# A change to a kernel

A Trainium2 kernel in raw Bass. Each change is traced through the code before it is run; then its result is given, and at the end why.

## The inputs

From the reference program:

~~~python
kernel_name = 'mk_gnn_resnorm_d4_gnn_r16_836a42'
~~~

The reference program's inputs, by name, type and shape:

~~~text
x: float32 [6250, 128]
src: int32 [100000]
dst: int32 [100000]
edge_attr_10: float32 [100000, 10]
edge_attr_4: float32 [100000, 4]
node_vec1: float32 [6250, 1]
L0_gnn_W_sc0: float32 [32, 32]
L0_gnn_W_sc1: float32 [32, 32]
L0_gnn_W_l10: float32 [32, 32]
L0_gnn_W_l11: float32 [32, 32]
L0_gnn_W_l20: float32 [64, 32]
L0_gnn_W_l21: float32 [64, 32]
L0_gnn_W_fc1: float32 [10, 100]
L0_gnn_W_fc2: float32 [100, 128]
L1_gnn_W_msg: float32 [128, 128]
L1_gnn_b_msg: float32 [128]
L1_gnn_W_att: float32 [256, 1]
L1_gnn_b_att: float32 [1]
L1_gnn_W_ih: float32 [384, 128]
L1_gnn_b_ih: float32 [384]
L1_gnn_W_hh: float32 [384, 128]
L1_gnn_b_hh: float32 [384]
L1_gnn_gamma: float32 [128]
L1_gnn_beta: float32 [128]
L2_gnn_W0: float32 [128, 128]
L2_gnn_b0: float32 [128]
L2_gnn_cw0: float32 [4]
L2_gnn_cb0: float32 [1]
L2_gnn_a0: float32 [1]
L2_gnn_g0: float32 [128]
L2_gnn_be0: float32 [128]
L2_gnn_blank0: float32 [128]
L2_gnn_W1: float32 [128, 128]
L2_gnn_b1: float32 [128]
L2_gnn_cw1: float32 [4]
L2_gnn_cb1: float32 [1]
L2_gnn_a1: float32 [1]
L2_gnn_g1: float32 [128]
L2_gnn_be1: float32 [128]
L2_gnn_blank1: float32 [128]
L3_gnn_enc_W: float32 [128, 128]
L3_gnn_enc_b: float32 [128]
L3_gnn_Wl0: float32 [256, 128]
L3_gnn_bl0: float32 [256]
L3_gnn_Wr0: float32 [256, 128]
L3_gnn_Wl1: float32 [256, 256]
L3_gnn_bl1: float32 [256]
L3_gnn_Wr1: float32 [256, 256]
L3_gnn_Wl2: float32 [256, 256]
L3_gnn_bl2: float32 [256]
L3_gnn_Wr2: float32 [256, 256]
L3_gnn_Wl3: float32 [128, 256]
L3_gnn_bl3: float32 [128]
L3_gnn_Wr3: float32 [128, 256]
L3_gnn_g0: float32 [256]
L3_gnn_b0: float32 [256]
L3_gnn_g1: float32 [256]
L3_gnn_b1: float32 [256]
L3_gnn_g2: float32 [256]
L3_gnn_b2: float32 [256]
L3_gnn_dec_W: float32 [128, 128]
L3_gnn_dec_b: float32 [128]
~~~

## The kernel

This version passes the check below. Parts that the changes do not touch are left out, as marked.

~~~python
import itertools
import math
from contextlib import ExitStack
import concourse.bass as bass
from concourse import mybir
F32 = mybir.dt.float32
I32 = mybir.dt.int32
F16 = mybir.dt.float16
BF16 = mybir.dt.bfloat16
ALU = mybir.AluOpType
ACT = mybir.ActivationFunctionType
DVE_E = mybir.EngineType.DVE
# ... lines 13 to 15 left out
P = 128
# ... lines 17 to 20 left out
GROUP_TILES = 4
RING = 4
GROUPS = 196
EDGE_TILES = -(-N_EDGES // P)
TILES = GROUPS * GROUP_TILES
ITERS = GROUPS // RING
WIN = 128
REGION = 6400
CHUNK = 448
CHUNKS = NP // CHUNK
MUL = 32
HID = 100
BASIS = 10
SLOTS = 4
# ... lines 35 to 37 left out
LOOK = 2
# ... lines 39 to 75 left out
NEAR_RUNS = runs_of(range(GATE_WINDOWS), NEAR_NODES, NEAR_STAGES)
# ... lines 77 to 86 left out
PARTS = 3
# ... lines 88 to 98 left out
BUILD_TURNS = GROUPS - 6
# ... lines 100 to 113 left out
        before = list(itertools.accumulate((WIDTHS[w] - 1 for w in windows), initial=0))
# ... lines 115 to 128 left out
def holds_back(value):
    return not isinstance(value, int) or value > 0
# ... lines 131 to 147 left out
class Scope:
# ... lines 149 to 162 left out
    def sb(self, name, shape, dt=F32):
        return self.stack.enter_context(self.nc.sbuf_tensor(f"{self.name}_{name}", shape, dt))
    def ps(self, name, shape):
        return self.stack.enter_context(self.nc.psum_tensor(f"{self.name}_{name}_ps", shape, F32))
    def sem(self, name):
        self.sems.append(self.nc.alloc_semaphore(f"{self.name}_{name}", self.first + len(self.sems)))
        return self.sems[-1]
    def block(self):
        return self.stack.enter_context(self.nc.Block())
class Gathers:
    def __init__(self, nc, slots):
        self.sems = [nc.alloc_semaphore(f"gathered{k}", 240 + k) for k in range(slots)]
        self.base = [0] * slots
    def count(self, k, tiles):
        return 16 * tiles + self.base[k]
# ... lines 178 to 180 left out
def cols(region, start, width):
    return region[:, bass.ds(start, width)]
class Loads:
    count = 0
# ... lines 185 to 208 left out
def table_phase(nc, name, sources, table, ident, func=None, params=None, rhs=None, row_scale=None, clear=(), loads=None):
    K = len(sources)
    SUB = 7
    W, count = SUB * P, BLOCKS // SUB
    width = K * P if rhs is None else rhs[0].shape[-1]
    with Scope(nc, name) as s:
        stage = s.sb("stage", [P, 2, K, W])
        rows = s.sb("rows", [P, 2, SUB, width])
# ... lines 217 to 225 left out
        def _(act):
            def body(i, c):
                if holds_back(i - 1):
                    act.wait_ge(flipped, i - 1)
                for k in range(K):
                    src = cols(sources[k], i * W, W)
                    if params is None:
                        ins = nc.scalar.activation(stage[:, c, k, :], src, ACT.Identity)
                    else:
                        scale, shift = params[k]
                        ins = nc.scalar.activation(stage[:, c, k, :], src, func, bias=shift, scale=scale)
                ins.then_inc(staged, 1)
# ... lines 238 to 240 left out
            def body(i, c):
                if holds_back(i - 1):
                    pe.wait_ge(evacuated, i - 1)
                pe.wait_ge(staged, i + 1)
                for b in range(SUB):
                    for k in range(K):
                        nodes = stage[:, c, k, b * P:(b + 1) * P]
                        if rhs is None:
                            at = (b * K + k) * P
                            ins = nc.tensor.transpose(turned[:, c, at:at + P], nodes, ident[:])
                        else:
                            ins = nc.tensor.matmul(turned[:, c, b * width:(b + 1) * width], nodes, rhs[k],
                                                   start=(k == 0), stop=(k == K - 1))
                ins.then_inc(flipped, 1)
# ... lines 255 to 257 left out
            def body(i, c):
                if holds_back(i - 1):
                    dve.wait_ge(stored[c], (i - c) * 8)
                dve.wait_ge(flipped, i + 1)
                found = turned[:, c, 0:SUB * width]
                if row_scale is None:
                    ins = nc.vector.tensor_copy(rows[:, c, :, :].rearrange("p b f -> p (b f)"), found)
                else:
                    ins = nc.vector.tensor_tensor(rows[:, c, :, :], found.rearrange("p (b f) -> p b f", f=width),
                                                  cols(row_scale, i * SUB, SUB).unsqueeze(2).broadcast_to([P, SUB, width]),
                                                  ALU.mult)
                ins.then_inc(evacuated, 1)
# ... lines 270 to 274 left out
            def body(i, c):
                sp.wait_ge(evacuated, i + 1)
                sp.dma_start(table[bass.ds(i * W, W), :].rearrange("(b p) f -> p b f", p=P), rows[:, c, :, :])\
                    .then_inc(stored[c], 16)
# ... lines 279 to 281 left out
def first_table_phase(nc, X, table, rhs, row_scale, clear, weight_terms, edge_in, left, parts, terms, edges_loaded, split_stored):
    SUB = 7
    W, count = SUB * P, BLOCKS // SUB
    with Scope(nc, "tab0") as s:
        stage, rows = s.sb("stage", [P, 2, W]), s.sb("rows", [P, 2, SUB, P])
# ... lines 287 to 299 left out
        def _(act):
            def first_term(q):
# ... lines 302 to 304 left out
                nc.scalar.activation(parts[q % 2][:, 0, :], left[q % LEFT], ACT.Copy).then_inc(first_made, 1)
# ... lines 306 to 349 left out
        def _(sp):
# ... lines 351 to 353 left out
            for i in range(max(count, SPLIT)):
                if i < count:
                    sp.wait_ge(evacuated, i + 1)
                    sp.dma_start(table[i * W:(i + 1) * W, :].rearrange("(b p) f -> p b f", p=P), rows[:, i % 2, :, :])\
# ... lines 358 to 378 left out
def split_table_phase(nc, name, sources, table, params, rhs, room, clear=()):
    K, TURNS = len(sources), 4
    width = rhs[0].shape[-1]
    SUB = 4
    chunks = [range(at, min(at + SUB, BLOCKS)) for at in range(0, BLOCKS, SUB)]
    count = len(chunks)
    words = 3 * SUB * PARTS * width // 2
    with Scope(nc, name) as s:
# ... lines 387 to 409 left out
        def _(act):
            def make_stage(i):
# ... lines 412 to 414 left out
                for k in range(K):
                    scale, shift = params[k]
                    ins = nc.scalar.activation(stage[:, i % 3, k, 0:n * P], sources[k][:, at:at + n * P], ACT.Relu,
                                               bias=shift, scale=scale)
# ... lines 419 to 421 left out
            for i in range(count):
# ... lines 423 to 427 left out
                nc.scalar.activation(term(i, 0), found(i), ACT.Copy).then_inc(first_made, 1)
# ... lines 429 to 464 left out
def norm_product_phase(nc, name, X, table, ident, eps, rhs, bias, plus=None, parts=None, rest=None, clear=(),
                       loads=None, room_free=()):
    SUB = 7
    W, count, width = SUB * P, BLOCKS // SUB, rhs.shape[-1]
    with Scope(nc, name) as s:
        stats, mv = s.sb("stats", [P, 2, SUB, 6]), s.sb("mv", [P, 2, SUB, 2])
        sd, rs, nm = s.sb("sd", [P, 2, SUB]), s.sb("rs", [P, 2, SUB]), s.sb("nm", [P, 2, SUB])
        rows = s.sb("rows", [P, 2, SUB, P])
# ... lines 473 to 514 left out
        def _(act):
            def restore(i):
                act.wait_ge(flipped_back, i + 1)
                nc.scalar.activation(X[:, i * W:(i + 1) * W], back[:, 0:W], ACT.Copy).then_inc(restored, 1)
# ... lines 519 to 521 left out
            def normalise(i):
# ... lines 523 to 526 left out
                for b in range(SUB):
                    ins = nc.scalar.activation(rows[:, c, b, :], turned[:, c, b * P:(b + 1) * P], ACT.Identity,
                                               bias=nm[:, c, b:b + 1], scale=rs[:, c, b:b + 1])
# ... lines 530 to 538 left out
        def _(pe):
# ... lines 540 to 549 left out
            def turn_back(i):
# ... lines 551 to 553 left out
                for b in range(SUB):
                    ins = nc.tensor.transpose(back[:, b * P:(b + 1) * P], rows[:, i % 2, b, :], ident[:])
# ... lines 556 to 650 left out
def norm_table_phase(nc, name, X, table, ident, eps, plus=None, normed_by=None, keep=True, clear=(), loads=None):
    SUB = 7
    W = SUB * P
    count = BLOCKS // SUB
    with Scope(nc, name) as s:
# ... lines 656 to 658 left out
        rows = s.sb("rows", [P, 2, SUB, P])
# ... lines 660 to 669 left out
        def _(pool):
            def add(i, c):
                if holds_back(i - 1):
# ... lines 673 to 685 left out
        def _(act):
            def scaled_addend(i, c):
                if holds_back(i - 1):
                    act.wait_ge(staged, i - 1)
                    act.sem_inc(tick_act, 1)
                nc.scalar.activation(addend[:, c, :], cols(plus, i * W, W), ACT.Identity, bias=normed_by[1],
                                     scale=normed_by[0]).then_inc(addend_made, 1)
            def normalise(i, c):
                act.wait_ge(aggregated, i + 1)
                nc.scalar.activation(sd[:, c, :], mv[:, c, :, 1], ACT.Sqrt, bias=eps[:, 0:1]).then_inc(rooted, 1)
                if holds_back(i - 1):
# ... lines 697 to 700 left out
                for b in range(SUB):
                    ins = nc.scalar.activation(rows[:, c, b, :], turned[:, c, b * P:(b + 1) * P], ACT.Identity,
                                               bias=nm[:, c, b:b + 1], scale=rs[:, c, b:b + 1])
                ins.then_inc(normed, 1)
            def body(i, c):
                if normed_by is None:
                    normalise(i, c)
                else:
                    scaled_addend(i, c)
                    if holds_back(i - 1):
                        normalise(i - 2, c)
# ... lines 712 to 715 left out
        def _(pe):
            def turn(i, c):
                if holds_back(i - 1):
# ... lines 719 to 723 left out
            def turn_back(i, c):
                if holds_back(i):
                    pe.wait_ge(restored, i)
                pe.wait_ge(normed, i + 1)
                for b in range(SUB):
                    ins = nc.tensor.transpose(back[:, b * P:(b + 1) * P], rows[:, c, b, :], ident[:])
                ins.then_inc(flipped_back, 1)
            def body(i, c):
                turn(i, c)
                if keep and holds_back(i):
                    turn_back(i - 1, 1 - c)
# ... lines 735 to 739 left out
        def _(dve):
# ... lines 741 to 743 left out
            def body(i, c):
                dve.wait_ge(flipped, i + 1)
                for b in range(SUB):
                    ins = nc.vector.bn_stats(stats[:, c, b, :], turned[:, c, b * P:(b + 1) * P])
                ins.then_inc(counted, 1)
                dve.wait_ge(counted, i + 1)
                dve.sem_inc(tick, 1)
                for b in range(SUB):
                    ins = nc.vector.bn_aggr(mv[:, c, b, :], stats[:, c, b, :])
                ins.then_inc(aggregated, 1)
                dve.wait_ge(rooted, i + 1)
                if holds_back(i - 1):
                    dve.wait_ge(normed, i - 1)
                nc.vector.reciprocal(rs[:, c, :], sd[:, c, :]).then_inc(inverted, 1)
                dve.wait_ge(inverted, i + 1)
                nc.vector.scalar_tensor_tensor(nm[:, c, :], mv[:, c, :, 0], -1.0, rs[:, c, :],
                                               ALU.mult, ALU.mult).then_inc(factored, 1)
                if keep and holds_back(i):
                    restore(i - 1, 1 - c)
# ... lines 763 to 767 left out
        def _(sp):
            if loads is not None:
                loads.issue(sp)
            def body(i, c):
                sp.wait_ge(normed, i + 1)
                sp.dma_start(table[bass.ds(i * W, W), :].rearrange("(b p) f -> p b f", p=P), rows[:, c, :, :])\
                    .then_inc(stored[c], 16)
# ... lines 775 to 777 left out
def batchnorm_params_phase(nc, name, items, stats, eps):
    with Scope(nc, name) as s:
        K = len(items)
        mv, sd, rs, ms = s.sb("mv", [P, K, 2]), s.sb("sd", [P, K]), s.sb("rs", [P, K]), s.sb("ms", [P, K])
        aggregated, rooted, step = s.sem("aggregated"), s.sem("rooted"), s.sem("step")
        block = s.block()
        @block.vector
        def _(dve):
            for k in range(K):
                nc.vector.bn_aggr(mv[:, k, :], stats[k]).then_inc(aggregated, 1)
            for k, (gamma, beta, scale, shift) in enumerate(items):
# ... lines 789 to 791 left out
                nc.vector.tensor_tensor(scale, rs[:, k:k + 1], gamma, ALU.mult).then_inc(step, 1)
                dve.wait_ge(step, 3 * k + 2)
                nc.vector.tensor_tensor(ms[:, k:k + 1], mv[:, k, 0:1], scale, ALU.mult).then_inc(step, 1)
# ... lines 795 to 801 left out
def add_normed_phase(nc, name, out, base, H, scale, shift):
    cuts = [0, NP // 2, NP]
    with Scope(nc, name) as s:
# ... lines 805 to 807 left out
        def _(act):
            for a, b in zip(cuts, cuts[1:]):
                nc.scalar.activation(H[:, a:b], H[:, a:b], ACT.Identity, bias=shift, scale=scale).then_inc(normed, 1)
# ... lines 811 to 815 left out
class TensorMath:
    def __init__(self, nc, T, w, y, y_ea0, ea, y_ea1, w2_y0, dot, prod_a, prod_b):
        by_channel = "p t (c u) -> p t c u"
        self.nc, self.by3, self.w2_y0, self.dot, self.y_ea1 = nc, [P, T, 3, MUL], w2_y0, dot, y_ea1
        self.w = w.rearrange("p (t c u) -> p t c u", c=4, u=MUL)
        self.y, self.y_ea0 = y.rearrange(by_channel, u=MUL), y_ea0.rearrange(by_channel, u=MUL)
        self.a, self.b = prod_a.rearrange(by_channel, u=MUL), prod_b.rearrange(by_channel, u=MUL)
# ... lines 823 to 825 left out
    def y1_times_ea1(self):
        return self.mult(self.y_ea1, self.y[:, :, 1:4, :], self.ea1)
    def y0_weighed(self):
        return self.mult(self.w2_y0, self.w[:, :, 1, :], self.y[:, :, 0, :])
    def dot_first(self):
        return self.nc.vector.tensor_tensor(self.dot[:, :, 0, :], self.y_ea1[:, :, 0, :], self.y_ea1[:, :, 1, :], ALU.add)
    def dot_second(self):
        return self.nc.vector.tensor_tensor(self.dot[:, :, 1, :], self.dot[:, :, 0, :], self.y_ea1[:, :, 2, :], ALU.add)
    def a_scalars(self):
        return self.mult(self.a[:, :, 0, :], self.w[:, :, 0, :], self.y_ea0[:, :, 0, :])
    def a_vectors(self):
        return self.mult(self.a[:, :, 1:4, :], self.w[:, :, 2:3, :].broadcast_to(self.by3), self.y_ea0[:, :, 1:4, :])
# ... lines 838 to 841 left out
class SlotMath:
    def __init__(self, nc, shape, extra, tiles, reaches, rank, slot_in):
        full, self.nc, self.reaches, self.rank, self.slot_in = [*shape, SLOTS], nc, reaches, rank, slot_in
        self.before = tiles(extra["dst_before"])
        self.dst, self.low, self.high = (tiles(extra[k]).unsqueeze(len(shape)).broadcast_to(full)
                                         for k in ("dst", "low", "high"))
    def last(self, ap, a, b):
        return ap[:, :, a:b] if len(ap.shape) == 3 else ap[:, :, :, a:b]
    def reach(self):
        return self.nc.vector.tensor_tensor(self.last(self.reaches, 1, SLOTS + 1), self.before, self.dst, ALU.is_equal)
    def rank_edges(self):
        return self.nc.vector.tensor_tensor(self.rank, self.last(self.reaches, 0, SLOTS),
                                            self.last(self.reaches, 1, SLOTS + 1), ALU.subtract)
    def place_low(self):
        return self.nc.vector.tensor_tensor(self.last(self.slot_in, 0, SLOTS), self.rank, self.low, ALU.mult)
    def place_high(self):
        return self.nc.vector.tensor_tensor(self.last(self.slot_in, SLOTS, 2 * SLOTS), self.rank, self.high, ALU.mult)
def tensor_pass(nc, gathers, name, table, width, idx, rel, iota, bases, aggs, extra):
    A = 2
    with Scope(nc, name) as s:
        rows = s.sb("rows", [P, RING, GROUP_TILES, width])
        hot = s.sb("hot", [P, 2, GROUP_TILES, WIN])
        sums = s.ps("sums", [P, 2, 512])
        gathered = gathers.sems
        hot_made, operands_made = s.sem("hot_made"), s.sem("operands_made")
# ... lines 867 to 877 stand in the diff
        n_acc = A
        build = LateBuild(nc, s, *extra["build"])
        block = s.block()
        @block.sync
        def _(sp):
            sp.wait_ge(extra["split_stored"], 16 * SPLIT)
            stages = list(range(*build.part))
            for i in range(ITERS + 1):
                if i >= 2:
                    sp.wait_ge(hidden_summed, RING * (i - 1))
                if i >= 1:
                    sp.wait_ge(terms_loaded, 16 * PARTS * i)
                wide = min(ROUND_COLS, EDGE_COLS - i * ROUND_COLS)
                for j in range(PARTS):
                    sp.dma_start(edge_terms[j * PARTS * BASIS:(j + 1) * PARTS * BASIS, i % 2, 0:wide],
                                 extra["edge_terms"][:, i * ROUND_COLS:i * ROUND_COLS + wide]).then_inc(terms_loaded, 16)
                for q in list(stages):
                    if build.stage_turn(q, BUILD_TURNS) < RING * (i - 1):
                        build.store(sp, stages.pop(0))
            for q in stages:
                build.store(sp, q)
            sp.wait_ge(build.counted, build.tiles)
            extra["attributes"].issue(sp)
            sp.wait_ge(terms_loaded, 16 * PARTS * (ITERS + 1))
            for c in range(2):
                sp.wait_ge(build.stored[c], 16 * len(range(c, len(build.runs), 2)))
        @block.gpsimd
        def _(pool):
            for q in range(GROUPS):
                h = q % RING
                if holds_back(q - RING + 1):
                    pool.wait_ge(summed, q - RING + 1)
                for t in range(GROUP_TILES):
                    at = q * GROUP_TILES + t
                    nc.gpsimd.indirect_dma_start(
                        rows[:, h, t, :], None, table, bass.IndirectOffsetOnAxis(ap=idx[:, at:at + 1], axis=0)
                    ).then_inc(gathered[h], 16)
        def load_bases(engine, at, count):
            _, values = nc.values_load_multi_w_load_instructions(
                bases[0:1, bass.ds(at, count)], engines=[engine], min_val=0, max_val=N_NODES - 1,
                skip_runtime_bounds_check_because="bases are nodes: 0 to N_NODES - 1")
# ... lines 919 to 948 stand in the diff
                if q >= 1:
                    pe.wait_ge(hidden_made, q)
                if q % RING == 0:
                    pe.wait_ge(terms_loaded, 16 * PARTS * (q // RING + 1))
                nc.tensor.matmul(hidden_ps[0:HID, :], extra["w_terms"],
                                 edge_terms[:, q // RING % 2, q % RING * 512:(q % RING + 1) * 512],
                                 start=True, stop=True).then_inc(hidden_summed, 1)
            def weights(q, r):
                if holds_back(q - 1):
                    pe.wait_ge(operands_made, q - 1)
                pe.wait_ge(hidden_made, q + 1)
                for t in range(GROUP_TILES):
                    ins = nc.tensor.matmul(weight_ps[:, r, t * P:(t + 1) * P], hidden[:, r, t * P:(t + 1) * P],
                                           extra["w_fc2"], start=True, stop=True)
                ins.then_inc(weight_made, 1)
            hidden_layer(0)
            hidden_layer(1)
            weights(0, 0)
            def body(i):
                for h in range(RING):
                    q, r = i * RING + h, h % 2
                    weights(q + 1, (h + 1) % 2)
                    hidden_layer(q + LOOK)
                    for t in build.turns(q, BUILD_TURNS):
                        build.products(pe, t)
                    if holds_back((q - 1) * n_acc):
                        pe.wait_ge(added, (q - 1) * n_acc)
                    pe.wait_ge(operands_made, q + 1)
                    for a, prod in enumerate((prod_a, prod_b)):
                        for t in range(GROUP_TILES):
                            ins = nc.tensor.matmul(sums[:, r, a * WIN:(a + 1) * WIN], prod[:, r, t, :], hot[:, r, t, :],
                                                   start=(t == 0), stop=(t == GROUP_TILES - 1))
                    ins.then_inc(summed, 1)
            for i in range(ITERS):
                body(i)
        @block.vector
        def _(dve):
            def add_up(q, r, start):
                dve.wait_ge(summed, q + 1)
                if holds_back(q * n_acc):
                    dve.wait_ge(added, q * n_acc)
                for a, region in enumerate(aggs):
                    into = cols(region, start, REACHES[q])
                    nc.vector.tensor_tensor(into, into, sums[:, r, a * WIN:a * WIN + REACHES[q]], ALU.add).then_inc(added, 1)
            def operands(i, h):
                q, r = i * RING + h, h % 2
                if holds_back(q - 1):
                    dve.wait_ge(summed, q - 1)
                shape = [P, GROUP_TILES, REACHED[q]]
                if q == 0:
                    dve.wait_ge(emptied, 1)
                nc.vector.tensor_tensor(hot[:, r, :, 0:REACHED[q]], iota[:, 0:REACHED[q]].unsqueeze(1).broadcast_to(shape),
                                        cols(rel, q * GROUP_TILES, GROUP_TILES).unsqueeze(2).broadcast_to(shape),
# ... lines 1002 to 1008 stand in the diff
                if holds_back(q):
                    dve.wait_ge(operands_made, q)
                m.y1_times_ea1().then_inc(step, 1)
                dve.wait_ge(weight_made, q + 1)
# ... lines 1013 to 1019 stand in the diff
                m.b_vectors()
                m.a_vectors()
                dve.wait_ge(dotted, q + 1)
                m.b_scalars().then_inc(operands_made, 1)
            nc.vector.memset(hot[:], 0.0).then_inc(emptied, 1)
            def body(i):
                starts = load_bases(DVE_E, i * RING, RING)
                for h in range(RING):
                    operands(i, h)
                    if not (isinstance(i, int) and i == 0 and h == 0):
                        add_up(i * RING + h - 1, (h - 1) % 2, starts[h])
            for i in range(ITERS):
                body(i)
            add_up(GROUPS - 1, (GROUPS - 1) % 2, load_bases(DVE_E, GROUPS, 1)[0])
            dve.wait_ge(added, GROUPS * n_acc)
    gathers.end_phase([GROUP_TILES * ITERS] * RING)
def gate_pass(nc, gathers, name, table, idx, rel, iota_half, bases, dense, agg, extra):
# ... lines 1037 to 1044 left out
    x, slot_sums, own = extra["x"], extra["slot_sums"], extra["own"]
    with Scope(nc, name) as s:
        rows = s.sb("rows", [P, RING, G, width])
        rel_half, hot_rel_half = s.sb("rel_half", [P, TILES - HOT_TILES], F16), extra["hot_rel"]
# ... lines 1049 to 1051 left out
        slot_in = extra["slot_room"].rearrange("p (r c t s) -> p r c t s", r=2, c=3, t=G)
        at_dense = s.sb("at_dense", [P, SUPER_COLS])
        counts, messages = s.sb("counts", [P, GATE_STREAM, SUPER_COLS], F16), extra["room"].rearrange("p (k f) -> p k f", k=GATE_STREAM)
# ... lines 1055 to 1061 left out
        gathered = gathers.sems
        prepared, filled, hot_made, reached, ranked = (s.sem(n) for n in ("prepared", "filled", "hot_made", "reached", "ranked"))
        sig_emptied = s.sem("sig_emptied")
        at_made, sig_made, operands_made, summed = (s.sem(n) for n in ("at_made", "sig_made", "operands_made", "summed"))
# ... lines 1066 to 1068 left out
        weighed, stepped, dense_added = s.sem("weighed"), s.sem("stepped"), s.sem("dense_added")
# ... lines 1070 to 1094 left out
        def _(pool):
            for j in range(COLD_GROUPS):
# ... lines 1097 to 1099 left out
                for t in range(tiles_of(HOT_GROUPS + j)):
                    at = (HOT_GROUPS + j) * G + t
                    nc.gpsimd.indirect_dma_start(
                        rows[:, h, t, :], None, table, bass.IndirectOffsetOnAxis(ap=idx[:, at:at + 1], axis=0)
                    ).then_inc(gathered[h], 16)
        @block.scalar
        def _(act):
            def gates(n):
# ... lines 1108 to 1112 left out
                if n > 0:
                    act.wait_ge(weighed, n)
# ... lines 1115 to 1125 left out
            def keep_dense():
                act.wait_ge(stepped, BLOCKS)
                nc.scalar.activation(kept, dense_ps[:, 0:SUPER_COLS], ACT.Copy).then_inc(dense_kept, 1)
            for j in range(COLD_GROUPS):
# ... lines 1130 to 1139 left out
                act.wait_ge(gathered[h], gathers.count(h, G * (j // RING) + tiles_of(HOT_GROUPS + j)))
# ... lines 1141 to 1143 left out
                for t in range(G):
                    ins = nc.scalar.activation(hot_sig[:, r, t, 0:reach], at_ps[:, 0:reach], ACT.Sigmoid, bias=rows[:, h, t, P:P + 1])
                ins.then_inc(sig_made, 1)
        @block.tensor
        def _(pe):
            def at_dst(j, base):
# ... lines 1150 to 1154 left out
                nc.tensor.matmul(at_ps[:, 0:reach], extra["w_dst"], cols(x, base, reach),
# ... lines 1156 to 1161 left out
            def at_dense_columns(u):
                if u > 0:
                    pe.wait_ge(weighed, u * BLOCKS)
                for at in range(0, SUPER_COLS, 512):
                    ins = nc.tensor.matmul(gate_ps[:, at:at + 512], extra["w_dst"], cols(x, u * SUPER_COLS + at, 512),
                                           start=True, stop=True)
                ins.then_inc(at_dense_summed, 1)
            def dense_step(n):
# ... lines 1170 to 1172 left out
                pe.wait_ge(weighed, n + 1)
# ... lines 1174 to 1180 left out
            for j in range(COLD_GROUPS):
# ... lines 1182 to 1194 left out
                pe.wait_ge(operands_made, j + 1)
                reach = REACHES[HOT_GROUPS + j]
                for t in range(G):
                    nc.tensor.matmul(sums[:, r, 0:WIN], rows[:, h, t, 0:P], hot_sig[:, r, t, :],
# ... lines 1199 to 1209 left out
        def _(dve):
# ... lines 1211 to 1234 left out
            def slot_operands(j):
# ... lines 1236 to 1244 left out
                fill_slots(SlotMath(nc, [P, 2, G], extra, both, reaches[:, r, 0:2, :, :], rank[:, 0:2, :, :], slot_in[:, r, 0:2, :, :]))
                if j in apart:
                    fill_slots(SlotMath(nc, [P, G], extra, alone, reaches[:, r, 2, :, :], rank[:, 2, :, :], slot_in[:, r, 2, :, :]))
            def weigh(n):
                k = n % GATE_STREAM
                dve.wait_ge(streamed[k], 32 * (n // GATE_STREAM + 1))
                dve.wait_ge(gates_made, n + 1)
                if n >= 2:
                    dve.wait_ge(stepped, n - 1)
                nc.vector.tensor_tensor(weighted[:, n % 2, :], counts[:, k, :], gate_ps[:, 0:SUPER_COLS], ALU.mult).then_inc(weighed, 1)
            def gate_one_hots(j):
# ... lines 1256 to 1259 left out
                nc.vector.tensor_tensor(hot_sig[:, r, :, 0:reach], hot[:, r, :, 0:reach], hot_sig[:, r, :, 0:reach],
                                        ALU.mult).then_inc(operands_made, 1)
# ... lines 1262 to 1289 left out
            nc.vector.tensor_scalar(extra["high"], extra["src"], 7, None, ALU.arith_shift_right)
# ... lines 1291 to 1293 left out
            nc.vector.tensor_scalar(extra["low"], extra["src"], P - 1, None, ALU.bitwise_and).then_inc(prepared, 1)
# ... lines 1295 to 1299 left out
            for j in range(COLD_GROUPS):
                one_hots(j)
                slot_operands(j)
                for n in steps_in[j]:
                    weigh(n)
# ... lines 1305 to 1323 left out
    gathers.end_phase(slot_tiles)
def width_of(tile):
    return next(width for width, end in zip(WIDTHS, HOT_CUTS[1:]) if tile < end)
def sage_pass(nc, gathers, name, table, width, hot_tiles, supers, idx, rel, iota_half, bases, room, aggs, own, inv_count):
    A, G = width // P, GROUP_TILES
    hot_groups = hot_tiles // G
    cold_groups = GROUPS - hot_groups
# ... lines 1331 to 1341 left out
    with Scope(nc, name) as s:
        rows = s.sb("rows", [P, RING, G, PARTS * width], BF16)
# ... lines 1344 to 1361 left out
        gathered = gathers.sems
        halved, hot_made, summed, scaled, added = (s.sem(n) for n in ("halved", "hot_made", "summed", "scaled", "added"))
# ... lines 1364 to 1383 left out
        def _(pool):
            for j in range(cold_groups):
# ... lines 1386 to 1388 left out
                for t in range(tiles_of(hot_groups + j)):
                    at = (hot_groups + j) * G + t
                    nc.gpsimd.indirect_dma_start(
                        rows[:, h, t, :], None, table, bass.IndirectOffsetOnAxis(ap=idx[:, at:at + 1], axis=0)
                    ).then_inc(gathered[h], 16)
        @block.scalar
        def _(act):
            def make_z(i):
# ... lines 1397 to 1399 left out
                for k, source in enumerate(own["sources"]):
# ... lines 1401 to 1404 left out
                    else:
                        scale, shift = own["params"][k]
                        ins = nc.scalar.activation(z_block[:, k, :], cols(source, i * P, P), ACT.Relu,
                                                   bias=shift, scale=scale)
# ... lines 1409 to 1413 left out
        def _(pe):
# ... lines 1415 to 1446 left out
            for j in range(cold_groups):
# ... lines 1448 to 1454 left out
                if j >= 2:
                    pe.wait_ge(scaled, j - 1)
                pe.wait_ge(hot_made, j + 1)
                pe.wait_ge(gathered[h], gathers.count(h, G * (j // RING) + tiles_of(hot_groups + j)))
                reach = REACHES[hot_groups + j]
                for a in range(A):
                    for t in range(G):
                        for part in range(PARTS):
                            at = part * width + a * P
                            ins = nc.tensor.matmul(sums[:, r, a * P:a * P + reach], rows[:, h, t, at:at + P], hot[:, r, t, 0:reach],
# ... lines 1465 to 1467 left out
        def _(dve):
# ... lines 1469 to 1485 left out
            def add_up(j, start):
# ... lines 1487 to 1494 left out
                ins.then_inc(scaled, 1)
                dve.wait_ge(scaled, j + 1)
# ... lines 1497 to 1548 left out
            add_up(cold_groups - 1, load_bases(bases, GROUPS, 1)[0])
# ... lines 1550 to 1554 left out
class Far:
    def __init__(self, nc, sb):
        self.any, self.group = sb("far_any", [1, 1], I32), sb("far_group", [1, WINDOWS], I32)
        self.shift = sb("far_shift", [P, WINDOWS])
        self.gathered = [nc.alloc_semaphore(f"far_gathered{k}", at) for k, at in enumerate((250, 228))]
        self.missed = sb("far_missed", [P, DENSE_TILES], BF16)
        self.beyond = sb("far_beyond", [P, TILES], BF16)
        self.passes, self.gathers = 0, [0, 0]
def prep_phase(nc, rel, bases, offsets, key, low, hot_rel, src_idx, wide_iota, far, inputs, ident, loads, pieces, pieces_loaded,
               last_loads, rooms):
    with Scope(nc, "prep") as s:
# ... lines 1566 to 1581 left out
        count_ps, base_ps, most_ps = s.ps("count", [P, 512]), s.ps("base", [P, 512]), s.ps("most", [1, 512])
        loaded, step, counted, turned = s.sem("loaded"), s.sem("step"), s.sem("counted"), s.sem("turned")
# ... lines 1584 to 1586 left out
        def _(sp):
# ... lines 1588 to 1591 left out
            sp.dma_start(base_bc[:], inputs["bases"][0:1, 1:1 + GROUPS].broadcast_to([P, GROUPS])).then_inc(loaded, 16)
# ... lines 1593 to 1599 left out
            sp.dma_start(reach_bc[:], inputs["reach"].broadcast_to([P, GROUPS])).then_inc(loaded, 16)
# ... lines 1601 to 1708 left out
def far_pass(nc, far, name, kind, table, width, hot_groups, src_dram, rel, iota, bases, aggs, extra):
    tensor, gate, plain = kind == "tensor", kind == "gate", kind == "sum"
    A = 1 if gate else 2 if tensor else width // P
    T, dense_groups = GROUP_TILES, 0 if tensor else hot_groups
    turn = far.passes // 3
    far_gathered, before = far.gathered[turn], far.gathers[turn]
    with Scope(nc, name) as s:
        idx = s.sb("idx", [P, T], I32)
        rows = s.sb("rows", [P, T, PARTS * width], BF16) if plain else s.sb("rows", [P, T, width])
# ... lines 1718 to 1720 left out
        loaded, step, hot_made, summed = s.sem("loaded"), s.sem("step"), s.sem("hot_made"), s.sem("summed")
        done, tick, sp_tick, operands_made = s.sem("done"), s.sem("tick"), s.sem("sp_tick"), s.sem("operands_made")
        targets = [(sums[a], P, aggs[a]) for a in range(A)]
        if tensor:
            edge_in, hidden = s.sb("edge_in", [BASIS, T * P]), s.sb("hidden", [HID, T * P])
            y_ea0, y_ea1 = s.sb("y_ea0", [P, T, P]), s.sb("y_ea1", [P, T, 3, MUL])
            w2_y0, dot = s.sb("w2_y0", [P, T, MUL]), s.sb("dot", [P, T, 2, MUL])
            prod_a, prod_b = s.sb("prod_a", [P, T, P]), s.sb("prod_b", [P, T, P])
            hidden_ps, weight_ps = s.ps("hidden", [P, 512]), s.ps("weight", [P, 512])
            hidden_summed, hidden_made, weight_made = s.sem("hidden_summed"), s.sem("hidden_made"), s.sem("weight_made")
            ea0_made, prepared = s.sem("ea0_made"), s.sem("prepared")
# ... lines 1732 to 1739 left out
        if plain:
            scaled_sums, scaled = s.sb("scaled_sums", [P, A, WIN]), s.sem("scaled")
        block = s.block()
        def windows(eng, body, group=True, start=False):
# ... lines 1744 to 1754 left out
        def _(sp):
            def body(w, g, _, missed):
                sp.wait_ge(done, w)
                sp.sem_inc(sp_tick, 1)
                sp.dma_start(idx[:], cols(src_dram, g * T, T)).then_inc(loaded, 16)
                if tensor:
                    sp.dma_start(edge_in[:], cols(extra["edge_in"], g * (T * P), T * P)).then_inc(loaded, 16)
# ... lines 1762 to 1764 left out
            def body(w, g, _, missed):
                pool.wait_ge(loaded, w * (32 if tensor else 16))
                pool.sem_inc(tick, 1)
                for t in range(T):
                    nc.gpsimd.indirect_dma_start(
                        rows[:, t, :], None, table, bass.IndirectOffsetOnAxis(ap=idx[:, t:t + 1], axis=0)
                    ).then_inc(far_gathered, 16)
            windows(pool, body, group=False)
        @block.scalar
        def _(act):
            if tensor:
                def body(w, g, _, missed):
                    act.wait_ge(hidden_summed, w)
                    nc.scalar.activation(hidden[:], hidden_ps[0:HID, 0:T * P], ACT.Silu,
                                         scale=1.0 / math.sqrt(BASIS)).then_inc(hidden_made, 1)
                    act.wait_ge(far_gathered, w * (16 * T) + before)
                    for t in range(T):
                        ins = nc.scalar.activation(y_ea0[:, t, :], rows[:, t, :], ACT.Copy,
                                                   scale=cols(extra["edge_attr"], g * (T * 4) + t * 4, 1))
                    ins.then_inc(ea0_made, 1)
                windows(act, body)
            if gate:
                def body(w, g, _, missed):
                    act.wait_ge(at_made, w)
                    act.wait_ge(far_gathered, w * (16 * T) + before)
                    for t in range(T):
                        ins = nc.scalar.activation(sig[:, t, :], at_ps[:, 0:WIN], ACT.Sigmoid, bias=rows[:, t, P:P + 1])
                    ins.then_inc(sig_made, 1)
                windows(act, body, group=False)
        @block.tensor
        def _(pe):
            def body(w, g, start, missed):
                if tensor:
# ... lines 1798 to 1804 left out
                    ins.then_inc(weight_made, 1)
# ... lines 1806 to 1812 left out
                else:
                    pe.wait_ge(operands_made, w)
# ... lines 1815 to 1833 left out
        def _(dve):
# ... lines 1835 to 1839 left out
            def body(w, g, start, missed):
# ... lines 1841 to 1855 left out
                if gate:
# ... lines 1857 to 1866 left out
                    nc.vector.tensor_tensor(hot_sig[:], hot[:], sig[:], ALU.mult).then_inc(operands_made, 1)
                if tensor:
# ... lines 1869 to 1873 left out
                    dve.wait_ge(weight_made, w)
# ... lines 1875 to 1879 left out
                    dve.wait_ge(ea0_made, w)
# ... lines 1881 to 1884 left out
                    m.b_scalars().then_inc(operands_made, 1)
                dve.wait_ge(summed, w)
                if plain:
# ... lines 1888 to 1890 left out
                    ins.then_inc(scaled, 1)
                    dve.wait_ge(scaled, w)
# ... lines 1893 to 1900 left out
def tensor_post_phase(nc, X, aggs, lhs, attr_bc, loads):
    with Scope(nc, "tpost") as s:
        acc = s.ps("acc", [P, 2, 512])
        scaled = s.sb("scaled", [P, 2, CHUNK])
        summed, weighed, added = s.sem("summed"), s.sem("weighed"), s.sem("added")
# ... lines 1906 to 1911 left out
        def _(pe):
            def body(i):
                for c in range(2):
                    n = i * 2 + c
                    if holds_back(n - 1):
                        pe.wait_ge(weighed, n - 1)
                    for k, region in enumerate([X] + aggs):
                        ins = nc.tensor.matmul(acc[:, c, 0:CHUNK], lhs[k], cols(region, n * CHUNK, CHUNK),
                                               start=(k == 0), stop=(k == len(aggs)))
                    ins.then_inc(summed, 1)
            looped(pe, CHUNKS // 2, body)
        @block.vector
        def _(dve):
            def body(i):
                for c in range(2):
                    n = i * 2 + c
                    dve.wait_ge(summed, n + 1)
                    if holds_back(n - 1):
                        dve.wait_ge(added, n - 1)
                    nc.vector.tensor_tensor(scaled[:, c, :], acc[:, c, 0:CHUNK], cols(attr_bc, n * CHUNK, CHUNK),
                                            ALU.mult).then_inc(weighed, 1)
                for c in range(2):
                    n = i * 2 + c
                    dve.wait_ge(weighed, n + 1)
                    nc.vector.tensor_tensor(cols(X, n * CHUNK, CHUNK), cols(X, n * CHUNK, CHUNK), scaled[:, c, :],
                                            ALU.add).then_inc(added, 1)
# ... lines 1938 to 1945 left out
        flipped, step = s.sem("flipped"), s.sem("step")
# ... lines 1947 to 1965 left out
def gru_phase(nc, X, agg, H, hidden_r, hidden_n, w, stats):
    W, count = 2 * CHUNK, CHUNKS // 2
    with Scope(nc, "gru") as s:
# ... lines 1969 to 1973 left out
        r_added, r_gated, z_gated, weighed = s.sem("r_added"), s.sem("r_gated"), s.sem("z_gated"), s.sem("weighed")
# ... lines 1975 to 1989 left out
            def body(i, _):
                if holds_back(i):
                    pe.wait_ge(r_added, i)
                products(i, r_ps, [(w["ih"][:, 0:P], agg)]).then_inc(r_summed, 1)
                if holds_back(i):
                    pe.wait_ge(z_gated, i)
                products(i, z_ps, [(w["ih"][:, P:2 * P], agg), (w["hh"][:, P:2 * P], X)]).then_inc(z_summed, 1)
                if holds_back(i):
                    pe.wait_ge(mixed, i)
                products(i, n_ps, [(w["ih"][:, 2 * P:3 * P], agg)]).then_inc(n_summed, 1)
# ... lines 2000 to 2002 left out
            def body(i, c):
                act.wait_ge(r_added, i + 1)
                nc.scalar.activation(r[:, c, :], pre_r[:, c, :], ACT.Sigmoid).then_inc(r_gated, 1)
                if holds_back(i - 1):
                    act.wait_ge(e_made, i - 1)
                act.wait_ge(z_summed, i + 1)
                nc.scalar.activation(chunks(z[:, c, :]), sums(z_ps), ACT.Sigmoid, bias=w["b_z"]).then_inc(z_gated, 1)
                act.wait_ge(mixed, i + 1)
                nc.scalar.activation(n[:, c, :], pre_n[:, c, :], ACT.Tanh, bias=w["b_in"]).then_inc(tanhed, 1)
# ... lines 2012 to 2014 left out
            def body(i, c):
                pool.wait_ge(tanhed, i + 1)
                nc.gpsimd.tensor_tensor(d[:, c, :], cols(X, i * W, W), n[:, c, :], ALU.subtract).then_inc(d_made, 1)
                pool.wait_ge(d_made, i + 1)
                nc.gpsimd.tensor_tensor(e[:, c, :], d[:, c, :], z[:, c, :], ALU.mult).then_inc(e_made, 1)
            looped_pairs(pool, count, body)
        @block.vector
        def _(dve):
# ... lines 2023 to 2029 left out
            def body(i, c):
                dve.wait_ge(r_summed, i + 1)
                if holds_back(i - 1):
                    dve.wait_ge(done, i - 1)
                nc.vector.tensor_tensor(chunks(pre_r[:, c, :]), chunks(cols(hidden_r, i * W, W)), sums(r_ps),
                                        ALU.add).then_inc(r_added, 1)
                dve.wait_ge(r_gated, i + 1)
                nc.vector.tensor_tensor(rh[:, c, :], r[:, c, :], cols(hidden_n, i * W, W), ALU.mult).then_inc(weighed, 1)
                dve.wait_ge(weighed, i + 1)
                dve.wait_ge(n_summed, i + 1)
                nc.vector.tensor_tensor(chunks(pre_n[:, c, :]), chunks(rh[:, c, :]), sums(n_ps),
                                        ALU.add).then_inc(mixed, 1)
                if holds_back(i):
                    finish(i - 1, 1 - c)
# ... lines 2044 to 2062 left out
class LateBuild:
    RINGS = 3
    def __init__(self, nc, s, share, part, key, low, offsets, same, iota, dense, stages, stored, room=None):
# ... lines 2066 to 2077 left out
        self.emptied = s.sem("emptied")
# ... lines 2079 to 2089 left out
    def turns(self, turn, count):
        return [t for t in range(self.tiles) if t * count // self.tiles == turn]
    def ended(self, t):
        return [w - self.first for w in range(self.first, self.end) if HOT_CUTS[w + 1] - 1 == self.start + t]
# ... lines 2094 to 2135 left out
    def evict(self, act, w):
        w, n = w + self.first, len(self.stages)
        q = self.run_of(w)
        first, end, wide = *self.runs[q], WIDTHS[w]
        if w == first and q >= n:
            act.wait_ge(self.stored[q % n], 16 * (q // n))
        act.wait_ge(self.counted, HOT_CUTS[w + 1] - self.start)
        stage = self.staged(q)
        if w == first and self.empties(q):
            half = self.columns(q) // 2
            self.nc.scalar.activation(self.stage_words(q).rearrange("p (b d) -> p b d", d=half),
                                      self.iota[:, 0:half].unsqueeze(1).broadcast_to([P, BLOCKS, half]),
                                      ACT.Copy, scale=0.0).then_inc(self.emptied, 1)
            act.wait_ge(self.emptied, sum(map(self.empties, range(self.part[0], q + 1))))
        if w > self.first:
            act.wait_ge(self.evicted, w - self.first)
        placed = w > first or self.apart and w == self.windows[0]
        at = self.position(ACT_E, HOT_CUTS[w], self.columns(q) - wide) if placed else 0
        self.nc.scalar.activation(stage[:, :, bass.ds(at, wide)],
                                  self.counts[:, 0:BLOCKS * wide].rearrange("p (d b) -> p b d", b=BLOCKS),
                                  ACT.Copy).then_inc(self.evicted, 1)
# ... lines 2157 to 2167 left out
def sort_phase(nc, gathers, name, X, H, table, slot_idx, w, ident, stats, spread, late):
    SUB, TURNED = 7, 3
    slot_uses = [len(range(b, BLOCKS, SUB)) for b in range(SUB)]
    with Scope(nc, name) as s:
        rows = s.sb("rows", [P, SUB, SLOTS, P])
# ... lines 2173 to 2178 left out
        gathered = gathers.sems
# ... lines 2180 to 2183 left out
        step, least_made, sorted_, flipped, done = (s.sem(n) for n in ("step", "least_made", "sorted", "flipped", "done"))
        build = LateBuild(nc, s, *late)
# ... lines 2186 to 2190 left out
        def _(pool):
            for n in range(BLOCKS):
# ... lines 2193 to 2195 left out
                for j in range(SLOTS):
# ... lines 2197 to 2199 left out
                    ).then_inc(gathered[b], 16)
# ... lines 2201 to 2221 left out
        def _(act):
            def lowest(n):
# ... lines 2224 to 2226 left out
                nc.scalar.activation(least[:, n % 2, :], t2[:, n % 2, 0, :], ACT.Identity, bias=w["cb"],
                                     scale=w["cw"][:, 0:1]).then_inc(least_made, 1)
            def finish(n):
                act.wait_ge(flipped, n + 1)
                nc.scalar.activation(cols(H, n * P, P), turned[:, n % TURNED, 0:P], ACT.Copy).then_inc(done, 1)
# ... lines 2232 to 2245 left out
        def _(dve):
# ... lines 2247 to 2250 left out
            for n in range(BLOCKS):
                b, c = n % SUB, n % 2
                turn = build.turns(n, BLOCKS)
                dve.wait_ge(gathered[b], gathers.count(b, SLOTS * (n // SUB + 1)))
# ... lines 2255 to 2303 left out
            def body(i):
                for c in range(2):
                    n = 2 * i + c
                    if holds_back(n - 1):
                        pe.wait_ge(added, n - 1)
                    for m in range(M):
                        for k in range(K):
                            ins = nc.tensor.matmul(acc[:, c, m, 0:CHUNK], wl[k][:, m * P:(m + 1) * P],
                                                   cols(means[k], n * CHUNK, CHUNK), start=(k == 0), stop=(k == K - 1))
                    ins.then_inc(summed, 1)
# ... lines 2314 to 2316 left out
            def body(i):
                for c in range(2):
                    n = 2 * i + c
                    dve.wait_ge(summed, n + 1)
                    for m in range(M):
                        out = cols(outs[m], n * CHUNK, CHUNK)
                        ins = nc.vector.tensor_tensor(out, out, acc[:, c, m, 0:CHUNK], ALU.add)
                    ins.then_inc(added, 1)
                    dve.wait_ge(added, n + 1)
                    dve.sem_inc(tick, 1)
                    for m in range(M):
                        chunk_stats(nc, stats[m], outs[m], n)
# ... lines 2329 to 2345 left out
def gnn_kernel(nc, inp, out):
    Scope.turn = Loads.count = 0
    gathers = Gathers(nc, 7)
    sbuf = ExitStack()
    with sbuf:
        def sb(name, shape, dt=F32):
            return sbuf.enter_context(nc.sbuf_tensor(name, shape, dt))
        def dram(name, shape, dt=F32):
            return nc.dram_tensor(name, shape, dt, kind="Internal").ap()
        X, A, B, C, D, E = (sb(n, [P, REGION]) for n in ("x", "ra", "rb", "rc", "rd", "re"))
# ... lines 2356 to 2363 left out
        scale, shift = sb("scale", [P, 2]), sb("shift", [P, 2])
# ... lines 2365 to 2383 left out
        with ExitStack() as st:
# ... lines 2385 to 2392 left out
            edge_attr = D[:, 0:TILES * 4]
# ... lines 2394 to 2459 left out
                    split_weights(nc, dve, s.sem("step"), fc1, fc1_left, fc1_terms)
# ... lines 2461 to 2469 left out
            tensor_extra = dict(edge_in=inp["edge_in"], edge_attr=edge_attr, w_fc1=fc1[:], w_fc2=fc2[:], w_terms=fc1_stack[:],
                                edge_terms=terms.rearrange("t (k c) -> (t k) c", k=BASIS), split_stored=split_stored,
                                attributes=node_attributes, room=D[:, TILES * 4:TILES * 4 + 2 * GROUP_TILES * P],
                                build=(0, (0, len(NEAR_RUNS)), build_key, build_low, offsets, build_same, build_iota,
# ... lines 2474 to 2625 left out
    before = []
# ... lines 2627 to 2708 left out
~~~

## The check

Each version is built for the chip and then run in the instruction-level simulator with its race detector on. The run must end, and the outputs must be finite and agree with the reference within bounds. A version can fail by a data race, a semaphore race, a deadlock, NaN or inf, wrong values, a read of memory that it has not written, or a refusal by the build. The simulator fills memory that was never written with NaN and refuses most reads of bytes that still belong to an earlier tile. The race detector takes semaphore waits and drains, with what follows from them, as order. Queue order serves between TensorE's matmuls and transposes, except in the row-tile case below; on another engine it does not order a compute instruction's write after an earlier compute instruction's read, whatever the distance. It also counts as data races, when nothing orders them, two engines on one PSUM bank and 32-partition quadrant, reads included; two matmuls from different row tiles of one tiling mode into one bank and quadrant; and two Pool instructions in which different Q7 cores both read or both write the same 16 partitions, the cores being counted from each operand's start partition. A wait on an engine's compute instruction covers its earlier compute instructions. Most reads of SBUF or PSUM bytes last written under another tensor's name are refused, padding included.

## Change 1, to the kernel above

~~~diff
--- before.py
+++ after.py
@@ -867,11 +867,11 @@
         summed, added = s.sem("summed"), s.sem("added")
         edge_terms = s.sb("edge_terms", [STACK, 2, ROUND_COLS], BF16)
         hidden = s.sb("hidden", [HID, 2, GROUP_TILES * P])
-        y_ea0, y_ea1 = s.sb("y_ea0", [P, 2, GROUP_TILES, P]), s.sb("y_ea1", [P, GROUP_TILES, 3, MUL])
+        y_ea1 = s.sb("y_ea1", [P, GROUP_TILES, 3, MUL])
         w2_y0, dot = s.sb("w2_y0", [P, GROUP_TILES, MUL]), s.sb("dot", [P, GROUP_TILES, 2, MUL])
         prod_a, prod_b = s.sb("prod_a", [P, 2, GROUP_TILES, P]), \
             extra["room"].rearrange("p (r t f) -> p r t f", r=2, t=GROUP_TILES)
-        ea0_made, step, dotted, emptied = s.sem("ea0_made"), s.sem("step"), s.sem("dotted"), s.sem("hot_emptied")
+        weighed, step, dotted, emptied = s.sem("weighed"), s.sem("step"), s.sem("dotted"), s.sem("hot_emptied")
         hidden_ps, weight_ps = s.ps("hidden", [P, 512]), s.ps("weight", [P, 2, 512])
         terms_loaded = s.sem("terms_loaded")
         hidden_summed, hidden_made, weight_made = s.sem("hidden_summed"), s.sem("hidden_made"), s.sem("weight_made")
@@ -919,30 +919,30 @@
             return values
         @block.scalar
         def _(act):
-            def silu(q, r):
-                if holds_back(q - 1):
+            def silu(q):
+                if q >= 2:
                     act.wait_ge(weight_made, q - 1)
                 act.wait_ge(hidden_summed, q + 1)
-                nc.scalar.activation(hidden[:, r, :], hidden_ps[0:HID, :], ACT.Silu,
+                nc.scalar.activation(hidden[:, q % 2, :], hidden_ps[0:HID, :], ACT.Silu,
                                      scale=1.0 / math.sqrt(BASIS)).then_inc(hidden_made, 1)
-            silu(0, 0)
-            def body(i):
-                for h in range(RING):
-                    q, r = i * RING + h, h % 2
-                    silu(q + 1, (h + 1) % 2)
-                    if holds_back(q - 1):
-                        act.wait_ge(operands_made, q - 1)
-                    act.wait_ge(gathered[h], gathers.count(h, GROUP_TILES * (i + 1)))
-                    for t in range(GROUP_TILES):
-                        ins = nc.scalar.activation(y_ea0[:, r, t, :], rows[:, h, t, :], ACT.Copy,
-                                                   scale=cols(extra["edge_attr"], (q * GROUP_TILES + t) * 4, 1))
-                    ins.then_inc(ea0_made, 1)
-                    for t in build.turns(q, BUILD_TURNS):
-                        for w in build.ended(t):
-                            build.evict(act, w)
+            def weigh(q):
+                act.wait_ge(weight_made, q + 1)
+                for t in range(GROUP_TILES):
+                    scaled = weight_ps[:, q % 2, t * P:(t + 1) * P].rearrange("p (c u) -> p c u", u=MUL)[:, 0:4:2, :]
+                    ins = nc.scalar.activation(scaled, scaled, ACT.Copy,
+                                               scale=cols(extra["edge_attr"], (q * GROUP_TILES + t) * 4, 1))
+                ins.then_inc(weighed, 1)
             act.wait_ge(extra["split_stored"], 16 * SPLIT)
-            for i in range(ITERS):
-                body(i)
+            silu(0)
+            silu(1)
+            weigh(0)
+            for q in range(GROUPS):
+                silu(q + LOOK)
+                if q + 1 < GROUPS:
+                    weigh(q + 1)
+                for t in build.turns(q, BUILD_TURNS):
+                    for w in build.ended(t):
+                        build.evict(act, w)
         @block.tensor
         def _(pe):
             def hidden_layer(q):
@@ -1002,7 +1002,7 @@
                                         ALU.is_equal).then_inc(hot_made, 1)
                 for t in build.turns(q, BUILD_TURNS):
                     build.one_hots(dve, t)
-                m = TensorMath(nc, GROUP_TILES, weight_ps[:, r, :], rows[:, h, :, :], y_ea0[:, r, :, :],
+                m = TensorMath(nc, GROUP_TILES, weight_ps[:, r, :], rows[:, h, :, :], rows[:, h, :, :],
                                cols(extra["edge_attr"], q * GROUP_TILES * 4, GROUP_TILES * 4), y_ea1[:],
                                w2_y0[:], dot[:], prod_a[:, r, :, :], prod_b[:, r, :, :])
                 dve.wait_ge(gathered[h], gathers.count(h, GROUP_TILES * (i + 1)))
@@ -1013,7 +1013,7 @@
                 m.y0_weighed().then_inc(step, 1)
                 dve.wait_ge(step, 3 * q + 1)
                 m.dot_first().then_inc(step, 1)
-                dve.wait_ge(ea0_made, q + 1)
+                dve.wait_ge(weighed, q + 1)
                 m.a_scalars()
                 dve.wait_ge(step, 3 * q + 3)
                 m.dot_second().then_inc(dotted, 1)
~~~

### Trace

1. Diff inventory, in order.
 - Setup: `y_ea0` (SBUF, [P,2,4,P]) is removed. Semaphore `ea0_made` is replaced by `weighed` in the same list position.
 - ScalarE: `silu` loses its slot argument and runs two ahead. The copy of `rows` into `y_ea0` goes, with its waits on `operands_made` and `gathered[h]`. A new `weigh(q)` scales channels 0 and 2 of `weight_ps[:, q % 2, ...]` in place in PSUM.
 - VectorE: `TensorMath` receives `rows` in place of `y_ea0`, and the wait on `ea0_made` becomes one on `weighed`.

2. Arithmetic. `[:, 0:4:2, :]` selects channels 0 and 2. `a_scalars` uses `self.w[:, :, 0, :]` and `a_vectors` uses `self.w[:, :, 2:3, :]`. `y0_weighed` uses channel 1, which stays unscaled. The product w·ea0·y therefore equals the old w·(y·ea0) up to rounding. The scale column `(q * GROUP_TILES + t) * 4` is the one used before. The lines of `b_scalars` and `b_vectors` are left out; no finding rests on them.

3. Operand legality. ScalarE may read and write PSUM, and fp32 is a 4-byte dtype. The scale is a [P,1] SBUF operand. On VectorE, `a_scalars` now reads `weight_ps` (PSUM) and `rows` (SBUF), which is one PSUM tensor. Each tile's output region equals its input, and the tiles are disjoint at 128 columns. SBUF use falls. `hidden[:, q % 2, :]` has the old slots.

4. Could the earlier `silu` deadlock? First trips: `silu(0)` needs `hidden_summed` 1. `silu(1)` needs 2, and `hidden_layer(1)` waits for `hidden_made` 1, which `silu(0)` gives. `weigh(0)` needs `weight_made` 1, and PE's `weights(0, 0)` needs `hidden_made` 1.
 - At q=0, `silu(2)` needs `weight_made` 1 and `hidden_summed` 3. PE body 0 issues `weights(1)` (needs `hidden_made` 2) and `hidden_layer(2)` (needs `hidden_made` 2). Both are met.
 - `weigh(1)` needs `weight_made` 2, which `weights(1)` gives.
 - At q=1, `silu(3)` needs `hidden_summed` 4. PE first runs the group 0 sums after `operands_made` 1, and VectorE reaches that after `weighed` 1, already given by `weigh(0)`.

5. Middle and last trips. At q=100, `silu(102)` needs `weight_made` 101 and `hidden_summed` 103. PE body 100 issues `weights(101)` after `operands_made` 100, then `hidden_layer(102)`. Neither needs anything later from ScalarE.
 - At q=195, `silu(197)` needs `weight_made` 196 and `hidden_summed` 198. PE issues `hidden_layer(197)`, the 198th, after `hidden_made` 197, supplied by `silu(196)`. No `weigh(196)` is issued, and VectorE's last wait is `weighed` 196, the total given by `weigh(0)` to `weigh(195)`. No cycle appears in the printed lines.
 - Evictions in ScalarE trip q follow `weigh(q+1)`. Their counts come from PE's `build.products` in body q, issued after `hidden_layer(q + LOOK)`, and need no later ScalarE work.

6. Reuse of `hidden` and `rows`. `silu(q+2)` overwrites the slot read by `weights(q)`, and its wait `weight_made >= q+1` covers that read. `rows[:, h]` is refilled only after `summed`, which follows `operands_made`, which is attached after the `rows` reads in `a_scalars` and `a_vectors`. VectorE keeps its own wait on `gathered[h]` before those reads. The removed ScalarE gather wait protected only the removed read.

7. PE reuse of the weight bank. `weights(q+2)` waits for `operands_made` q+1. VectorE raises that only after `dve.wait_ge(weighed, q + 1)`, so `weigh(q)` has finished. PE and `weigh` are ordered in both directions.

8. Is VectorE ordered against `weigh(q)`? `weight_ps` is [P, 2, 512] fp32: 2 KiB per slot, one bank for each q % 2. The VectorE lines are:
 - `m.y1_times_ea1().then_inc(step, 1)`
 - `dve.wait_ge(weight_made, q + 1)`
 - `m.y0_weighed().then_inc(step, 1)`
 - `dve.wait_ge(step, 3 * q + 1)`, `m.dot_first()`
 - `dve.wait_ge(weighed, q + 1)`, `m.a_scalars()`

 `y0_weighed` reads channel 1 of bank q % 2 before the wait on `weighed`. ScalarE's `weigh(q)` reads and writes the same bank after the very same condition, `act.wait_ge(weight_made, q + 1)`.

9. Test for a hidden order at q=0. ScalarE passes `silu(1)`, waits for `weight_made` 1 and scales bank 0. VectorE passes its gather wait, runs `y1_times_ea1`, waits for `weight_made` 1 and reads bank 0. No ScalarE wait before `weigh(0)` depends on VectorE's `y0_weighed(0)`, and no VectorE wait before it depends on `weighed` 1.
 - At q=1, `weigh(1)` follows `silu(2)` and `weight_made` 2. `y0_weighed(1)` follows `operands_made` 1 and `weight_made` 2. VectorE has observed only `weighed` 1 by then. The pair is unordered again, on bank 1.

10. Do the disjoint channels save it? The bytes do not overlap, channel 1 against channels 0 and 2. The Trainium skill's PSUM page says ScalarE and VectorE on one bank and 32-partition quadrant collide whatever the address, reads included, and that the hardware does not arbitrate. Both instructions cover the same 128 partitions. The gather wait on VectorE may often delay it past `weigh(0)`, but the detector takes only semaphore waits and drains as order. Before the change ScalarE never touched `weight_ps` in this pass; only PE and VectorE did, joined by `weight_made` and `operands_made`.

11. Weighing. Deadlock, arithmetic, legality and slot reuse all close. What remains is an unordered ScalarE read and write against a VectorE read in one PSUM bank, present from group 0 on every schedule. The forecast is a data race of the bank-conflict kind between `weigh(q)` and `y0_weighed`.

Verdict before the run: it fails with a data race (chance of passing: 4 in 100).

### Result

The version failed with a data race.

~~~text
PsumBankConflict: PSUM bank conflict (core 0): Activation READ(pass0_weight_ps) and the earlier DVE READ(pass0_weight_ps) both use PSUM bank 3, partitions 0-31, and nothing orders them: the earlier instruction is DVE instruction #161 and engine Activation is only synchronized with DVE instructions through #153.
Prior Instruction I-13098 : DVE TensorTensor wait:S[pass0_weight_made]>=1 out=[dt.float32@pass0_w2_y0_set:[[128, 128], [1, 128]]] in=[dt.float32@pass0_weight_ps_set+32:[[1024, 128], [128, 4], [1, 32]], dt.float32@pass0_rows_set:[[2048, 128], [128, 4], [1, 32]]] op=AluOpType.mult  update:S[pass0_step]++1
Current Instruction I-3557 : ACT Activation wait:S[pass0_weight_made]>=1 out=[dt.float32@pass0_weight_ps_set:[[1024, 128], [64, 2], [1, 32]]] in=[dt.float32@pass0_weight_ps_set:[[1024, 128], [64, 2], [1, 32]], 0, dt.float32@rd_set:[[6400, 128], [1, 1]], 0] func=ActivationFunctionType.Copy 
~~~

## Trying a fix

Steps 8 to 10 found this: DVE instruction #161 is `y0_weighed(0)`, the ACT instruction is `weigh(0)`; both wait for `weight_made` 1 and use bank 3. DVE must wait for `weighed` first. Separately, `silu(197)` has no consumer and no later wait covers it, so it is dropped.

~~~diff
--- before.py
+++ after.py
@@ -938,6 +938,6 @@
             weigh(0)
             for q in range(GROUPS):
-                silu(q + LOOK)
                 if q + 1 < GROUPS:
+                    silu(q + LOOK)
                     weigh(q + 1)
                 for t in build.turns(q, BUILD_TURNS):
@@ -1010,9 +1010,8 @@
                     dve.wait_ge(operands_made, q)
                 m.y1_times_ea1().then_inc(step, 1)
-                dve.wait_ge(weight_made, q + 1)
+                dve.wait_ge(weighed, q + 1)
                 m.y0_weighed().then_inc(step, 1)
                 dve.wait_ge(step, 3 * q + 1)
                 m.dot_first().then_inc(step, 1)
-                dve.wait_ge(weighed, q + 1)
                 m.a_scalars()
                 dve.wait_ge(step, 3 * q + 3)
~~~

`weighed` q+1 follows `weight_made` q+1, so one wait orders every DVE read of the bank after both PE and `weigh(q)`. `weigh(q+2)` is ordered after those reads through `operands_made` and `weights(q+2)`. The `step` counts stay. `silu(196)` still supplies `hidden_made` 197 for `hidden_layer(197)`. Nothing that `weigh(q)` needs comes from the DVE lines now held back, so a deadlock is unlikely; a fault in left-out lines remains possible. Chance of passing: 90 in 100.

The patched version passed the check.

The run confirms that the version with both hunks passes the check; the patched version was not run on a chip. The moved wait cures the fault and keeps the in-place scaling. It gives up the overlap of `y0_weighed` and `dot_first` with `weigh(q)`. Dropping `silu(197)` is a separate precaution: no run tested it alone, and no message named it. The printed lines show no other place to mend.

## Why change 1 failed

The check's bank clause decides the case, and the Trainium skill's PSUM page gives the same rule: two engines on one bank and quadrant must be ordered, reads and disjoint columns included. Before the change ScalarE's scaling read `rows` and wrote `y_ea0` in SBUF, which left `weight_ps` to PE and VectorE. A chip run would be exposed too: that page measures ScalarE-read against VectorE-read as a collision with status 1004 and mostly wrong read data.

The trace in hindsight. Steps 8 to 10 decided it and hold: the shared `weight_made` condition, the late `weighed` wait, and the bank rule that disjoint channels do not escape. The result settles the pair at q = 0; slot 0, which step 9 calls bank 0, is physical bank 3. Step 10's remark that the gather wait "may often delay it" was a guess and carries no weight; the message calls the DVE read the earlier one. Step 2 set the unprinted bodies of `b_scalars` and `b_vectors` aside. The patched version keeps the scaling and the reuse of the slots and passes, which supports the closures on arithmetic, legality and slot reuse. For deadlock the support is less direct, since the patched version also drops the `silu(197)` that step 5 traced.

To carry over. When a change makes ScalarE rescale a PSUM tile in place, check that every VectorE access to that bank and quadrant, even a read of columns left unscaled, is ordered against the rescaling, before it or after it. A wait of both engines for the matmul that feeds them does not order the two.
